# A change to a kernel

A Trainium2 kernel in Tile for eight cores. Each change is traced through the code before it is run; then its result is given, and at the end why.

## The inputs

From the reference program:

~~~python
kernel_name = 'mk_cond_seq_d2_seqx_r4_732997'
~~~

The reference program's inputs, by name, type and shape, before any split over the cores:

~~~text
x: bfloat16 [32, 256, 256]
cond_2048: bfloat16 [32, 512]
mask_BxSx1_fk1: bfloat16 [32, 256, 1]
mask_BxS_ff1: bfloat16 [32, 256]
L0_cond_ln_w: bfloat16 [256]
L0_cond_ln_b: bfloat16 [256]
L0_cond_Wq: bfloat16 [256, 256]
L0_cond_bq: bfloat16 [256]
L0_cond_Wk: bfloat16 [256, 256]
L0_cond_bk: bfloat16 [256]
L0_cond_Wv: bfloat16 [256, 256]
L0_cond_bv: bfloat16 [256]
L0_cond_W_emb: bfloat16 [512, 512]
L0_cond_b_emb: bfloat16 [512]
L0_cond_ln2_w: bfloat16 [256]
L0_cond_ln2_b: bfloat16 [256]
L0_cond_W_out: bfloat16 [256, 256]
L0_cond_b_out: bfloat16 [256]
L1_cond_norm_w: bfloat16 [256]
L1_cond_norm_b: bfloat16 [256]
L1_cond_q_w: bfloat16 [256, 256]
L1_cond_q_b: bfloat16 [256]
L1_cond_k_w: bfloat16 [256, 256]
L1_cond_k_b: bfloat16 [256]
L1_cond_v_w: bfloat16 [256, 256]
L1_cond_v_b: bfloat16 [256]
L1_cond_emb_w: bfloat16 [512, 512]
L1_cond_emb_b: bfloat16 [512]
L1_cond_sb_norm_w: bfloat16 [256]
L1_cond_sb_norm_b: bfloat16 [256]
L1_cond_out_w: bfloat16 [256, 256]
L1_cond_out_b: bfloat16 [256]
~~~

## The kernel

This version passes the check below. Parts that the changes do not touch are left out, as marked.

~~~python
import concourse.tile as tile
from concourse import mybir
from concourse.libnrt import PhysicalAddress, get_dma_mask_from_physical, logical_to_physical_core_id
from concourse.masks import make_identity
BF = mybir.dt.bfloat16
F32 = mybir.dt.float32
AF = mybir.ActivationFunctionType
ALU = mybir.AluOpType
SHARD = ("core_a", "core_b", "hbm")
EPS = 1e-5
NB = 4
L0, L1 = "L0_cond_", "L1_cond_"
SPLIT = (0,)
FILL = (0, 0, 0, 2)
LIMIT = 128 * 8 * NB * 50
OFFSETS = (0.0, 9.0, 16.0, 24.0)
PULL = 0.003
CHOICE = {}
NUDGE = {}
def input_shard_spec():
    return {
        "x": (SHARD, None, None),
        "cond_2048": (SHARD, None),
        "mask_BxSx1_fk1": (SHARD, None, None),
        "mask_BxS_ff1": (SHARD, None),
    }
class Plan:
    HOP = {"PE": 0.2, "DVE": 0.16, "ACT": 0.15, "Pool": 0.1, "SP": 0.65, "DMA": 1.5, "NET": 1.3}
    OWN = {"PE": 0.0, "DVE": 0.13, "ACT": 0.15, "Pool": 0.06, "SP": 0.0, "DMA": 0.0, "NET": 0.0}
    TICK, PHASE, WARM_COLUMNS = 3.41333, 8.66, 3060
    def __init__(self, slots):
        self.ops = []
        self.slots = dict(slots)
        self.pool_of = {}
        self.parts = {}
        self.where = {}
    def rotating(self, name, pool):
        self.pool_of[name] = (pool, "y", "s") if pool == "m" else (pool,)
    def op(self, eng, cost, fn, r=(), w=(), b=0, lag=None, base=0.0, alt=(), cols=None, warm=None, drain=0.0):
        i = len(self.ops)
        deps = set()
        for t in r:
            for wr, rd in self._touching(t):
                deps.update(wr)
        for t in w:
            for wr, rd in self._touching(t):
                deps.update(wr)
                deps.update(rd)
        for t in w:
            n, p = self._split(t)
            parts = self.parts.setdefault(n, {})
            if p is None:
                parts.clear()
            parts[p] = ([i], [])
        for t in r:
            n, p = self._split(t)
            self.parts.setdefault(n, {}).setdefault(p, ([], []))[1].append(i)
        bufs = {t[0] if isinstance(t, tuple) else t for t in (*r, *w)}
        self.ops.append(dict(eng=eng, cost=cost, fn=fn, alts=[(eng, cost, fn), *alt], deps=deps - {i}, bufs=[x for x in bufs if x in self.pool_of], cols=cost * 1200 if cols is None else cols, still=cols is not None and cols < 200, warm=warm or cost * 0.61, drain=drain, w=tuple(w), b=b, lag=lag, base=base))
        return i
    @staticmethod
    def _split(t):
        return t if isinstance(t, tuple) else (t, None)
    def _touching(self, t):
        n, p = self._split(t)
        return [v for k, v in self.parts.get(n, {}).items() if p is None or k is None or k == p]
    def lag(self, i, j):
        a = self.ops[i]
        if a["lag"] is not None:
            return a["lag"]
        return self.OWN[a["eng"]] if a["eng"] == self.ops[j]["eng"] else self.HOP[a["eng"]]
    def on_array(self, o, t, columns):
        tick = int((t + self.PHASE) / self.TICK)
        if o["still"]:
            columns[tick] = columns.get(tick, 0.0) + o["cols"]
            return t + o["cost"]
        left = 1.0
        while True:
            cost = o["cost"]
            if columns.get(tick - 1, 0.0) >= self.WARM_COLUMNS:
                cost = o["warm"] * (1.0 if columns.get(tick - 2, 0.0) >= self.WARM_COLUMNS else 0.82)
            edge = (tick + 1) * self.TICK - self.PHASE
            if t + left * cost <= edge:
                columns[tick] = columns.get(tick, 0.0) + left * o["cols"]
                return t + left * cost
            part = (edge - t) / cost
            columns[tick] = columns.get(tick, 0.0) + part * o["cols"]
            left -= part
            t = edge
            tick += 1
    def schedule(self, offsets, pull=0.0, choice=None, nudge=None):
        ops = self.ops
        n = len(ops)
        succ = [[] for _ in range(n)]
        for j, o in enumerate(ops):
            o["eng"], o["cost"], o["fn"] = o["alts"][0]
            for i in o["deps"]:
                succ[i].append(j)
        tail = [0.0] * n
        for i in range(n - 1, -1, -1):
            tail[i] = ops[i]["cost"] + max([self.lag(i, j) + tail[j] for j in succ[i] if ops[j]["b"] == ops[i]["b"]], default=0.0)
        nudge = nudge or {}
        choice = choice or {}
        key = [offsets[o["b"]] - tail[i] + o["base"] + nudge.get(i, 0.0) for i, o in enumerate(ops)]
        columns = {}
        left = [len(o["deps"]) for o in ops]
        preds = [sorted(o["deps"]) for o in ops]
        reader = {}
        gaps = {"DVE": [], "ACT": [], "Pool": []}
        scores = False
        touches, holds, free_at = {}, {}, {p: [0.0] * k for p, k in self.slots.items()}
        for o in ops:
            for x in o["bufs"]:
                touches[x] = touches.get(x, 0) + 1
        clock = {e: 0.0 for e in self.HOP}
        pending = [i for i in range(n) if not left[i]]
        order, self.end = [], {}
        def slot(x):
            best = None
            for q in self.pool_of[x]:
                m = min(free_at[q], default=float("inf"))
                if best is None or m < best[0]:
                    best = (m, q)
                if scores:
                    break
            return best
        def place(i, e, cost):
            t = 0.0
            for p in preds[i]:
                o = ops[p]
                lag = o["lag"] if o["lag"] is not None else self.OWN[e] if o["eng"] == e else self.HOP[o["eng"]]
                t = max(t, self.end[p] + lag)
            for x in ops[i]["bufs"]:
                if x not in holds:
                    t = max(t, slot(x)[0])
                elif e != "PE" and x in reader and reader[x][0] != e:
                    t = max(t, reader[x][1])
            for g0, g1 in gaps.get(e, ()):
                u = max(g0, t)
                if u + cost <= g1:
                    return u
            return max(clock[e], t)
        while pending:
            best = None
            for i in pending:
                k = choice.get(i, 0)
                e, cost, _ = ops[i]["alts"][k]
                t = place(i, e, cost)
                v = (t + pull * key[i], key[i], i, k, t)
                if best is None or v < best:
                    best = v
            _, _, i, k, t = best
            assert t < float("inf"), "no order fits the buffers"
            o = ops[i]
            o["eng"], o["cost"], o["fn"] = e, _, _ = o["alts"][k]
            for x in o["bufs"]:
                if x not in holds:
                    m, q = slot(x)
                    free_at[q].remove(m)
# ... lines 160 to 187 left out
    def emit(self):
        for i in self.schedule(OFFSETS, PULL, CHOICE, NUDGE):
            self.ops[i]["fn"]()
def kernel(tc, ins, outs):
# ... lines 192 to 199 left out
    ):
        every = [cp.tile([128, 8, 512], BF, name=f"every{b}") for b in range(NB - 1)]
        every.append([cp.tile([128, 8, 256], BF, name=f"every{NB - 1}_{t}") for t in range(2)])
        redo = [cp.tile([128, 8, 512], BF, name=f"redo{b}") for b in range(NB)]
        flags = cp.tile([128, 8, 2], F32, name="flags")
# ... lines 205 to 210 left out
def build(nc, tc, cc, ins, out, every, redo, flags, cp, pools):
    V, G, A, T, S = nc.vector, nc.gpsimd, nc.scalar, nc.tensor, nc.sync
    pid_sp = S.partition_id()
    P = Plan(dict(e=8, s=2, y=1, m=3))
    tiles = {}
    stage = [0]
    def sb(name, shape, dt=BF):
        if name not in tiles:
            tiles[name] = cp.tile(shape, dt, name=name)
        return tiles[name]
    def rot(name, pool, shape, dt):
        P.rotating(name, pool)
        key = (stage[0], name)
        def get():
            if key not in tiles:
                q = P.where.get(name, pool)
                tiles[key] = pools[q].tile(shape, dt, name="r_" + q, tag=q)
            return tiles[key]
        return get
    rank = [0]
    lanes = []
    def load(eng, dst, src, w, us=0.02, cost=0.38):
        rank[0] += 1
        e = {"SP": S, "ACT": A, "Pool": G}[eng]
        w = w if isinstance(w, list) else [w]
        r = []
        if eng != "Pool":
            r = [f"lane{lanes[-8]}"] if len(lanes) >= 8 else []
            lanes.append(rank[0])
        cost = {"SP": cost, "ACT": 0.72, "Pool": cost + 0.12}[eng]
        lag = (4.2 if eng == "Pool" else 2.13) + us - cost
        P.op(eng, cost, lambda: e.dma_start(out=dst, in_=src), r=r, w=[*w, f"lane{rank[0]}"], lag=lag, base=-20000.0 + 100.0 * rank[0])
    xs = sb("xs", [128, NB, 2, 256])
    x = [xs[:, b] for b in range(NB)]
    recips = sb("recips", [128, NB, 50], F32)
    vA, vB, vC = sb("vA", [6, 128]), sb("vB", [24, 128]), sb("vC", [14, 128])
    w = [sb(f"w{l}", [128, 2, 768]) for l in range(2)]
    wo = [sb(f"wo{l}", [128, 2, 256]) for l in range(2)]
    we = [sb(f"we{l}", [128, 4, 512]) for l in range(2)]
    rw = [sb(f"rw{l}", [128, 256]) for l in range(2)]
    rf, wf = sb("rf", [128, 256]), sb("wf", [128, 2, 768])
    orow = sb("orow", [128, 2, 256])
    ob = sb("ob", [128, 256])
    xr = [sb(f"xr_{b}", [128, 2, 256], F32) for b in range(NB)]
    ones2 = sb("ones", [128, 256])
    ones = ones2[:, 0:128]
    ident = sb("ident", [128, 128])
    bmask, bm = sb("bmask", [128, 128]), sb("bm", [128, 2, 128])
    mk = [sb(f"mk{l}", [128, NB, 2]) for l in range(2)]
    mhalf = sb("mhalf", [128, 2], F32)
    warm = sb("warm", [128, 1], F32)
    zero = sb("zero", [128, 1], F32)
    eo = sb("eo", [128, 2], F32)
    def load_x(a, e):
        load("SP", xs[:, a:e], ins["x"][a:e].rearrange("b (p j) d -> p b j d", j=2), [f"x{b}" for b in range(a, e)], 0.4 * (e - a))
    def load_rows(t, name, r0, src, eng, n=2):
        load(eng, t[r0:r0 + n, :], ins[src][:].rearrange("(c p) -> c p", p=128), (name, r0))
    def load_w(l, i, src, eng="SP"):
        load(eng, w[l][:, :, i * 256:(i + 1) * 256], ins[src][:].rearrange("(c p) n -> p c n", p=128), (f"w{l}", i), 0.38, 0.72)
    def load_k(t, name, src, eng="SP"):
        load(eng, t[:], ins[src].rearrange("(c p) n -> p c n", p=128), name, 0.38 if t.shape[1] == 2 else 1.56, 0.72)
    def load_row(l, src, eng):
        load(eng, rw[l][0:1, :], ins[src][:].unsqueeze(0), f"rw{l}")
    def load_bias(t, name, src, eng):
        load(eng, t[0:1], ins[src][:].unsqueeze(0).unsqueeze(1).to_broadcast([1, 2, 256]), name)
    P.op("DVE", 0.05, lambda: V.memset(warm[:], 0.0), w=["warm"], base=-1000)
    P.op("Pool", 1.48, lambda: None, w=["entry"], base=-30000)
    P.op("Pool", 0.05, lambda: G.memset(zero[:], 0.0), w=["zero"], base=-1000)
    P.op("Pool", 0.5, lambda: make_identity(nc, ident[:]), w=["ident"], base=-1001)
    P.op("DVE", 0.05, lambda: V.memset(mhalf[:], -0.5), w=["mhalf"], base=-1000)
    for l in range(2):
        P.op("DVE", 0.14, lambda l=l: V.memset(rw[l][:], 0.0), w=[f"rw{l}"], base=-990 + l)
    P.op("DVE", 0.14, lambda: V.memset(rf[:], 0.0), w=["rf"], base=-980)
    P.op("DVE", 0.28, lambda: V.memset(orow[:], 0.0), w=["orow0"], base=-990)
    def mk_ones():
        V.memset(ones2[:], 0.0)
        V.memset(ones2[0:1, :], 1.0)
    P.op("DVE", 0.53, mk_ones, w=["ones"], base=-900)
    def mk_bmask():
        V.memset(bmask[:], 0.0)
        for h in range(4):
            V.memset(bmask[32 * h:32 * h + 32, 32 * h:32 * h + 32], 1.0)
    P.op("DVE", 0.35, mk_bmask, w=["bmask"], base=-900)
    load_x(0, 1)
    load_rows(vA, "vA", 0, L0 + "ln_w", "ACT")
    load("Pool", vB[8:24, :], ins["cond_2048"][:].rearrange("b (k p) -> (b k) p", p=128), ("vB", 8))
    load_w(0, 1, L0 + "Wk")
    load_rows(vA, "vA", 2, L0 + "ln_b", "ACT")
    load("Pool", mk[0][:], ins["mask_BxSx1_fk1"].rearrange("b (p j) o -> p b (j o)", j=2), "mk0", 0.2, 0.64)
    load_x(1, NB)
    load_rows(vA, "vA", 4, L0 + "bq", "ACT")
    load_rows(vB, "vB", 0, L0 + "ln2_w", "Pool")
    load_w(0, 2, L0 + "Wv")
    load_w(0, 0, L0 + "Wq")
    load_row(0, L0 + "bv", "ACT")
    P.op("ACT", 1.45, lambda: A.activation(warm[:], warm[:], AF.Exp), r=["warm"], w=["warm"], base=-20000 + 100 * rank[0] + 50)
    load_rows(vB, "vB", 2, L0 + "ln2_b", "SP")
    load_rows(vB, "vB", 4, L0 + "b_emb", "SP", 4)
    load_k(we[0], "we0", L0 + "W_emb")
    load_k(wo[0], "wo0", L0 + "W_out")
    load_bias(orow, "orow0", L0 + "b_out", "SP")
    load_rows(vC, "vC", 0, L1 + "norm_w", "SP")
    load_rows(vC, "vC", 2, L1 + "norm_b", "SP")
    load_rows(vC, "vC", 12, L1 + "q_b", "SP")
    load_w(1, 0, L1 + "q_w")
    load_w(1, 1, L1 + "k_w")
    load_rows(vC, "vC", 4, L1 + "sb_norm_w", "SP")
    load_rows(vC, "vC", 6, L1 + "sb_norm_b", "SP")
    load_rows(vC, "vC", 8, L1 + "emb_b", "SP", 4)
    load_w(1, 2, L1 + "v_w")
    load("SP", mk[1][:], ins["mask_BxS_ff1"].rearrange("b (p j) -> p b j", j=2), "mk1", 0.02)
    load_row(1, L1 + "v_b", "SP")
    load_k(we[1], "we1", L1 + "emb_w")
    load_k(wo[1], "wo1", L1 + "out_w")
    load("SP", ob[:], ins[L1 + "out_b"][:].unsqueeze(0).to_broadcast([128, 256]), "ob")
    vx0 = [sb(f"vx0_{b}", [128, 2, 2, 130]) for b in range(NB)]
    vx1 = [sb(f"vx1_{b}", [128, 2, 16, 17]) for b in range(NB)]
    attx = [sb(f"attx{b}", [128, 2, 132]) for b in range(NB)]
    em = [sb(f"em{l}", [128, NB, 2], F32) for l in range(2)]
    mm = [sb(f"mm{l}", [128, NB, 2], F32) for l in range(2)]
    for l in range(2):
        mt = sb(f"mt{l}", [128, NB, 2], F32)
        P.op("Pool", 0.16, lambda l=l, mt=mt: G.tensor_scalar(mt[:], mk[l][:], 1e6, -1e6, op0=ALU.mult, op1=ALU.add), r=[f"mk{l}"], w=[f"mt{l}"])
        P.op("ACT", 0.1, lambda l=l, mt=mt: A.activation(em[l][:], mt[:], AF.Exp), r=[f"mt{l}"], w=[f"em{l}"])
        P.op("Pool", 0.16, lambda l=l: G.tensor_tensor(mm[l][:], em[l][:], mk[l][:], op=ALU.mult), r=[f"em{l}", f"mk{l}"], w=[f"mm{l}"])
    for b in range(NB):
        P.op("Pool", 0.13, lambda b=b: G.tensor_copy(vx0[b][:, :, :, 128:129].rearrange("p t g o -> p t (g o)"), em[0][:, b, :].unsqueeze(2).to_broadcast([128, 2, 2])),
             r=["em0"], w=[(f"vx0_{b}", "m")], b=b)
        P.op("Pool", 0.15, lambda b=b: G.tensor_copy(vx1[b][:, :, :, 16:17].rearrange("p t h o -> p t (h o)"), em[1][:, b, :].unsqueeze(2).to_broadcast([128, 2, 16])),
             r=["em1"], w=[(f"vx1_{b}", "m")], b=b)
    def mk_eo():
        idv = ident[:].rearrange("p (a e i) -> p e a i", e=2, i=16)
        for e in range(2):
            V.tensor_reduce(eo[:, e:e + 1], idv[:, e], axis=mybir.AxisListType.XY, op=ALU.add)
    P.op("DVE", 0.27, mk_eo, r=["ident"], w=["eo"])
    def to_cols(vt, name, n):
        c = sb("cols_" + name, [128, n], F32)
        pt = rot("pt_" + name, "m", [128, 64], BF)
        P.op("PE", 0.11, lambda: T.transpose(pt()[:, 0:n], vt[0:n, :], ident[0:n, 0:n]), r=[name, "ident"], w=["pt_" + name], cols=n)
        P.op("DVE", 0.08, lambda: V.tensor_copy(c[:], pt()[:, 0:n]), r=["pt_" + name], w=["cols_" + name])
        return c
    cA, cB, cC = to_cols(vA, "vA", 6), to_cols(vB, "vB", 24), to_cols(vC, "vC", 14)
    lnw, lnb = (cA[:, 0:2], cC[:, 0:2]), (cA[:, 2:4], cC[:, 2:4])
    lnc = ("cols_vA", "cols_vC")
    ebq = sb("ebq", [128, 2], F32)
    P.op("ACT", 0.1, lambda: A.activation(ebq[:], cA[:, 4:6], AF.Exp), r=["cols_vA"], w=["ebq"])
    for g in range(2):
        P.op("DVE", 0.165, lambda g=g: V.tensor_scalar(bm[:, g], bmask[:], ebq[:, g:g + 1], None, op0=ALU.mult), r=["bmask", "ebq"], w=[("bm", g)],
             alt=[("Pool", 0.4, lambda g=g: G.tensor_scalar(bm[:, g], bmask[:], ebq[:, g:g + 1], zero[:], op0=ALU.mult, op1=ALU.add))])
    def indicator(b):
        for g in range(2):
            G.tensor_copy(attx[b][:, g, 128:132], bm[:, g, 0:128:32])
    for b in range(NB):
        P.op("Pool", 0.26, lambda b=b: indicator(b), r=["bm"], w=[(f"attx{b}", "i")], b=b)
    lnbh = sb("lnbh", [128, 2])
    P.op("DVE", 0.07, lambda: V.tensor_copy(lnbh[:], lnb[1]), r=[lnc[1]], w=["lnbh"])
    for i in range(3):
        def on_dve(i=i):
            for c in range(2):
                V.tensor_scalar(wf[:, c, i * 256:i * 256 + 256], w[1][:, c, i * 256:i * 256 + 256], lnw[1][:, c:c + 1], None, op0=ALU.mult)
        def on_pool(i=i):
            for c in range(2):
                G.tensor_scalar(wf[:, c, i * 256:i * 256 + 256], w[1][:, c, i * 256:i * 256 + 256], lnw[1][:, c:c + 1], zero[:], op0=ALU.mult, op1=ALU.add)
        P.op("Pool", 1.06, on_pool, r=[("w1", i), lnc[1], "zero"], w=[("wf", i)], alt=[("DVE", 0.4, on_dve)])
    pr = rot("pr", "m", [128, 2, 256], F32)
    bq1 = sb("bq1", [128, 2], F32)
    def shift():
        for c in range(2):
            T.matmul(pr()[0:1, 0], lnbh[:, c:c + 1], w[1][:, c, 512:768], start=(c == 0), stop=(c == 1))
        for d in range(2):
            for c in range(2):
                T.matmul(pr()[:, 1, d:d + 1], w[1][:, c, d * 128:d * 128 + 128], lnbh[:, c:c + 1], start=(c == 0), stop=(c == 1))
    P.op("PE", 0.53, shift, r=["lnbh", ("w1", 0), ("w1", 2)], w=["pr"], cols=516)
    P.op("DVE", 0.335, lambda: V.tensor_tensor(rf[0:1, :], pr()[0:1, 0], rw[1][0:1, :], op=ALU.add), r=["pr", "rw1", "rf"], w=["rf"])
    P.op("DVE", 0.07, lambda: V.tensor_tensor(bq1[:], pr()[:, 1, 0:2], cC[:, 12:14], op=ALU.add), r=["pr", "cols_vC"], w=["bq1"])
    us, thc, scT = sb("us", [128, 16], F32), sb("thc", [128, 16], F32), sb("scT", [128, 16])
    P.op("DVE", 0.08, lambda: V.tensor_scalar(us[:], cB[:, 8:24], 0.5, None, op0=ALU.mult), r=["cols_vB"], w=["us"])
    P.op("ACT", 0.11, lambda: A.activation(thc[:], us[:], AF.Tanh), r=["us"], w=["thc"])
    P.op("DVE", 0.09, lambda: V.scalar_tensor_tensor(scT[:], thc[:], 1.0, us[:], op0=ALU.add, op1=ALU.mult), r=["us", "thc"], w=["scT"])
    emb = {}
    for l, (lw, lb, eb, dep) in enumerate(((cB[:, 0:2], cB[:, 2:4], cB[:, 4:8], "cols_vB"), (cC[:, 4:6], cC[:, 6:8], cC[:, 8:12], "cols_vC"))):
        pe = rot(f"pe{l}", "m", [128, 4, NB], F32)
        def mm_e(l=l, pe=pe):
            for m in range(4):
                for k in range(4):
                    T.matmul(pe()[:, m], we[l][:, k, m * 128:m * 128 + 128], scT[:, k:16:4], start=(k == 0), stop=(k == 3))
        P.op("PE", 0.38, mm_e, r=["scT", f"we{l}"], w=[f"pe{l}"], cols=64)
        es = sb(f"es{l}", [128, 4, NB], F32)
        P.op("DVE", 0.1, lambda l=l, pe=pe, es=es, eb=eb: V.tensor_tensor(es[:], pe()[:], eb.unsqueeze(2).to_broadcast([128, 4, NB]), op=ALU.add),
             r=[f"pe{l}", dep], w=[f"es{l}"])
        hw = sb(f"hw{l}", [128, 4], F32)
        tb = sb(f"tb{l}", [128, 2, NB], F32)
        Am, Bm = sb(f"Am{l}", [128, 2, NB], F32), sb(f"Bm{l}", [128, 2, NB], F32)
        cols = [128, 2, NB]
        def halves(hw=hw, lw=lw, lb=lb):
            G.tensor_scalar(hw[:, 0:2], lw, 0.5, 0.0, op0=ALU.mult, op1=ALU.add)
            G.tensor_scalar(hw[:, 2:4], lb, 0.5, 0.0, op0=ALU.mult, op1=ALU.add)
        P.op("Pool", 0.3, halves, r=[dep], w=[f"hw{l}"])
        P.op("DVE", 0.09, lambda hw=hw, tb=tb, es=es: V.scalar_tensor_tensor(tb[:], es[:, 0:2], 1.0, hw[:, 2:4].unsqueeze(2).to_broadcast(cols), op0=ALU.add, op1=ALU.mult),
             r=[f"es{l}", f"hw{l}"], w=[f"tb{l}"])
        P.op("DVE", 0.09, lambda hw=hw, Am=Am, es=es: V.scalar_tensor_tensor(Am[:], es[:, 0:2], 1.0, hw[:, 0:2].unsqueeze(2).to_broadcast(cols), op0=ALU.add, op1=ALU.mult),
             r=[f"es{l}", f"hw{l}"], w=[(f"AB{l}", 0)])
        P.op("DVE", 0.09, lambda Bm=Bm, tb=tb, es=es: V.scalar_tensor_tensor(Bm[:], es[:, 2:4], 0.5, tb[:], op0=ALU.mult, op1=ALU.add),
             r=[f"es{l}", f"tb{l}"], w=[(f"AB{l}", 1)])
        emb[l] = (Am, Bm)
    BOTH = (0, 1)
    HALVES = [(0,), (1,)]
    def rng(ts):
        return ts[0], ts[-1] + 1
    def layernorm(src, sname, tag, b, ts):
        st, mv = sb(f"st_{tag}", [128, 2, 6], F32), sb(f"mv_{tag}", [128, 2, 2], F32)
        ve, rs, ng = sb(f"ve_{tag}", [128, 2], F32), sb(f"rs_{tag}", [128, 2], F32), sb(f"ng_{tag}", [128, 2], F32)
        z = sb(f"z_{b}", [128, 2, 256])
        st2 = sb("st2", [128, 2, 6], F32)
        a, e = rng(ts)
        k = ts[0]
        for t in ts:
            if (tag, t) == (f"n1_{NB - 1}_1", 1) and stage[0] == 0:
                for q in range(2):
                    P.op("DVE", 0.2, lambda t=t, q=q: V.bn_stats(st2[:, q], src[:, t, q * 128:q * 128 + 128]), r=[(sname, (t, 2 * q))], w=[(f"st_{tag}", (t, q))], b=b)
                P.op("DVE", 0.08, lambda t=t: V.bn_aggr(mv[:, t], st2[:]), r=[(f"st_{tag}", (t, q)) for q in range(2)], w=[(f"mv_{tag}", t)], b=b)
                continue
            P.op("DVE", 0.335, lambda t=t: V.bn_stats(st[:, t], src[:, t]), r=[(sname, t)], w=[(f"st_{tag}", t)], b=b)
            P.op("DVE", 0.075, lambda t=t: V.bn_aggr(mv[:, t], st[:, t]), r=[(f"st_{tag}", t)], w=[(f"mv_{tag}", t)], b=b)
        P.op("DVE", 0.07, lambda: V.tensor_scalar(ve[:, a:e], mv[:, a:e, 1], EPS, None, op0=ALU.add),
             r=[(f"mv_{tag}", t) for t in ts], w=[(f"ve_{tag}", k)], b=b,
             alt=[("Pool", 0.16, lambda: G.tensor_scalar(ve[:, a:e], mv[:, a:e, 1], EPS, 0.0, op0=ALU.add, op1=ALU.add))])
        P.op("Pool", 0.35 + 0.16 * len(ts), lambda: G.tensor_tensor(rs[:, a:e], ve[:, a:e], mhalf[:, a:e], op=ALU.pow), r=[(f"ve_{tag}", k), "mhalf"], w=[(f"rs_{tag}", k)], b=b)
        for t in ts:
            def on_pool(t=t):
                G.tensor_scalar(ng[:, t:t + 1], mv[:, t, 0:1], -1.0, 0.0, op0=ALU.mult, op1=ALU.add)
                G.tensor_scalar(z[:, t], src[:, t], ng[:, t:t + 1], rs[:, t:t + 1], op0=ALU.add, op1=ALU.mult)
            def on_dve(t=t):
                V.tensor_scalar(z[:, t], src[:, t], mv[:, t, 0:1], rs[:, t:t + 1], op0=ALU.subtract, op1=ALU.mult)
            P.op("DVE", 0.256, on_dve, r=[(f"rs_{tag}", k), (f"mv_{tag}", t)] + ([(sname, t)] if (tag, stage[0]) != (f"n1_{NB - 1}_1", 0) else [(sname, (t, 0)), (sname, (t, 2))]), w=[(f"z_{b}", t)], b=b, alt=[("Pool", 0.7, on_pool)])
        return z, f"z_{b}"
    def flip(z, zname, tag, b, ts):
        pz = rot(f"pz_{tag}{ts[0]}", "m", [128, 2, 256], BF)
        def f():
            for t in ts:
                for c in range(2):
                    T.transpose(pz()[:, c, t * 128:t * 128 + 128], z[:, t, c * 128:c * 128 + 128], ident[:])
        P.op("PE", 0.215 * len(ts), f, r=[(zname, t) for t in ts] + ["ident"], w=[f"pz_{tag}{ts[0]}"], b=b)
        return pz, f"pz_{tag}{ts[0]}"
    def affine(src, sname, dst, dname, sc, bi, deps, b, ts):
        a, e = ts[0] * 128, ts[-1] * 128 + 128
        for c in range(2):
            P.op("DVE", 0.13 + (e - a) * 0.00075, lambda c=c: V.tensor_scalar(dst[:, c, a:e], src()[:, c, a:e], sc(c), bi(c), op0=ALU.mult, op1=ALU.add),
                 r=[sname, *deps], w=[(dname, (c, ts[0]))], b=b,
                 alt=[("ACT", 0.24 + (e - a) * 0.00083, lambda c=c: A.activation(dst[:, c, a:e], src()[:, c, a:e], AF.Identity, scale=sc(c), bias=bi(c)))])
        return [(dname, (c, ts[0])) for c in range(2)]
    def modulate_project(y, yname, l, b, resid, rname, dst, dname, ts, chunked=False):
        tag = f"n{l}_{b}_{ts[0]}"
        z, zn = layernorm(y, yname, tag, b, ts)
        pz, pn = flip(z, zn, tag, b, ts)
        Am, Bm = emb[l]
        a, e = ts[0] * 128, ts[-1] * 128 + 128
        m0, m1 = rng(ts)
        u, th, g = sb(f"u_{b}", [128, 2, 256]), sb(f"th_{b}", [128, 2, 256]), sb(f"g_{b}", [128, 2, 256])
        po = rot(f"po{l}_{b}_{ts[0]}", "m", [128, 2, 256], F32)
        pon = f"po{l}_{b}_{ts[0]}"
        if chunked:
            un = affine(pz, pn, u, f"u_{b}", lambda c: Am[:, c, b:b + 1], lambda c: Bm[:, c, b:b + 1], [f"AB{l}"], b, ts)
            for c in range(2):
                P.op("ACT", 0.095 + (e - a) / 1200, lambda c=c: A.activation(th[:, c, a:e], u[:, c, a:e], AF.Tanh), r=[un[c]], w=[(f"th_{b}", (ts[0], c))], b=b)
            for c in range(2):
                P.op("DVE", 0.068 + (e - a) / 960, lambda c=c: V.scalar_tensor_tensor(g[:, c, a:e], th[:, c, a:e], 1.0, u[:, c, a:e], op0=ALU.add, op1=ALU.mult),
                     r=[un[c], (f"th_{b}", (ts[0], c))], w=[(f"g_{b}", (ts[0], c))], b=b)
                def f(c=c):
                    if l == 0 and c == 0:
                        T.matmul(po()[:, m0:m1].rearrange("p t n -> p (t n)"), ones, orow[:, m0:m1].rearrange("p t n -> p (t n)"), start=True, stop=False)
                    for t in ts:
                        T.matmul(po()[:, t], g[:, c, t * 128:t * 128 + 128], wo[l][:, c], start=(l == 1 and c == 0), stop=(c == 1 and (l == 1 or t == ts[-1])))
                P.op("PE", (0.43 if l == 0 and c == 0 else 0.215) * len(ts), f, r=[(f"g_{b}", (ts[0], c)), f"wo{l}"] + (["orow0", "ones"] if l == 0 and c == 0 else []), w=[pon], b=b)
        else:
            un = affine(pz, pn, u, f"u_{b}", lambda c: Am[:, c, b:b + 1], lambda c: Bm[:, c, b:b + 1], [f"AB{l}"], b, ts)
            P.op("ACT", 0.1 + 2 * (e - a) / 1200, lambda: A.activation(th[:, :, a:e], u[:, :, a:e], AF.Tanh), r=un, w=[(f"th_{b}", ts[0])], b=b)
            def on_pool():
                G.tensor_scalar(g[:, :, a:e], th[:, :, a:e], 1.0, 0.0, op0=ALU.add, op1=ALU.add)
                G.tensor_tensor(g[:, :, a:e], g[:, :, a:e], u[:, :, a:e], op=ALU.mult)
            P.op("DVE", 0.068 + 2 * (e - a) / 960, lambda: V.scalar_tensor_tensor(g[:, :, a:e], th[:, :, a:e], 1.0, u[:, :, a:e], op0=ALU.add, op1=ALU.mult),
                 r=[*un, (f"th_{b}", ts[0])], w=[(f"g_{b}", ts[0])], b=b,
                 alt=[("Pool", 1.15 * len(ts), on_pool)])
            def f():
                if l == 0:
                    T.matmul(po()[:, m0:m1].rearrange("p t n -> p (t n)"), ones, orow[:, m0:m1].rearrange("p t n -> p (t n)"), start=True, stop=False)
                for t in ts:
                    for c in range(2):
                        T.matmul(po()[:, t], g[:, c, t * 128:t * 128 + 128], wo[l][:, c], start=(l == 1 and c == 0), stop=(c == 1 and (l == 1 or t == ts[-1])))
            P.op("PE", (0.64 if l == 0 else 0.43) * len(ts), f, r=[(f"g_{b}", ts[0]), f"wo{l}"] + (["orow0", "ones"] if l == 0 else []), w=[pon], b=b)
        P.op("DVE", 0.068 + len(ts) * 0.267, lambda: V.tensor_tensor(dst(m0, m1), po()[:, m0:m1], resid[:, m0:m1], op=ALU.add),
             r=[pon] + [(rname, t) for t in ts], w=[(dname, t) for t in ts], b=b)
    def project_T(pname, l, i, xT, xn, b):
        p = rot(pname, "m", [128, 2, 256], F32)
        wt, wn, _, _ = source(l, i)
        for dc in range(2):
            for ts in sorted({k[1] for _, k in xn}):
                whole = not any(k[1] for _, k in xn)
                a, e = (0, 256) if whole else (ts * 128, ts * 128 + 128)
                def f(dc=dc, a=a, e=e):
                    for c in range(2):
                        T.matmul(p()[:, dc, a:e], wt[:, c, i * 256 + dc * 128:i * 256 + dc * 128 + 128], xT[:, c, a:e], start=(c == 0), stop=(c == 1))
                P.op("PE", 0.43 if whole else 0.22, f, r=[n for n in xn if n[1][1] == ts] + [wn], w=[(pname, (dc, ts))], b=b)
        return p
    def source(l, i):
        return (wf, ("wf", i), rf, "rf") if l else (w[0], ("w0", i), rw[0], "rw0")
    def project(pname, l, i, xT, xn, b, bias=False):
        p = rot(pname, "m", [128, 2, 256], F32)
        wt, wn, rt, rn = source(l, i)
        def f():
            for t in range(2):
                if bias:
                    T.matmul(p()[:, t], ones, rt[:], start=True, stop=False)
                for c in range(2):
                    T.matmul(p()[:, t], xT[:, c, t * 128:t * 128 + 128], wt[:, c, i * 256:i * 256 + 256], start=(c == 0 and not bias), stop=(c == 1))
        P.op("PE", 1.28 if bias else 0.86, f, r=[*xn, wn] + [rn, "ones"] * bias, w=[pname], b=b)
        return p
# ... lines 528 to 538 left out
            P.op("DVE", 0.068 + (e - a) * 0.00103, lambda pz=pz, a=a, e=e: V.tensor_copy(xT[:, :, a:e], pz()[:, :, a:e]),
                 r=[pn], w=[(f"xT_{b}", (0, ts[0]))], b=b,
                 alt=[("ACT", 0.06 + (e - a) * 0.00167, lambda pz=pz, a=a, e=e: A.copy(xT[:, :, a:e], pz()[:, :, a:e]))])
            names.append((f"xT_{b}", (0, ts[0])))
        return xT, names
    def masked_v(pv, pn, vx, vname, mmul, b, h, l):
        def on_act():
            for t in range(2):
                A.activation(vx[:, t], pv()[:, t].rearrange("p (h l) -> p h l", h=h), AF.Copy, scale=mmul[:, b, t:t + 1])
        P.op("DVE", 0.61, lambda: V.tensor_tensor(vx, pv()[:].rearrange("p t (h l) -> p t h l", h=h),
                                                mmul[:, b].unsqueeze(2).unsqueeze(3).to_broadcast([128, 2, h, 256 // h]), op=ALU.mult),
             r=[pn, f"mm{l}"], w=[(vname, "v")], b=b, alt=[("ACT", 0.72, on_act)])
    def layer0(b, groups):
        xT, xn = normed_T(x[b], f"x{b}", 0, b, groups)
        ek, eq = sb(f"ek{b}", [128, 2, 256]), sb(f"eq{b}", [128, 2, 256])
        pk = project(f"pk0_{b}", 0, 1, xT, xn, b)
        P.op("ACT", 0.478, lambda: A.activation(ek[:], pk()[:], AF.Exp), r=[f"pk0_{b}"], w=[f"ek{b}"], b=b)
        pv = project(f"pv0_{b}", 0, 2, xT, xn, b, True)
        masked_v(pv, f"pv0_{b}", vx0[b][:, :, :, 0:128], f"vx0_{b}", mm[0], b, 2, 0)
        pq = project_T(f"pq0_{b}", 0, 0, xT, xn, b)
        P.op("ACT", 0.478, lambda: A.activation(eq[:], pq()[:], AF.Exp), r=[f"pq0_{b}"], w=[f"eq{b}"], b=b)
        layer0_mix(b, bm)
        for ts in groups:
            modulate_project(tiles[f"y_{b}"], f"y_{b}", 0, b, x[b], f"x{b}", lambda m0, m1: x1[b][:, m0:m1], f"x1_{b}", ts, b in SPLIT)
    def layer0_mix(b, mask):
        ek, eq = tiles[f"ek{b}"], tiles[f"eq{b}"]
        pa = rot(f"pa{b}", "m", [128, 2, 130], F32)
        def f():
            for g in range(2):
                for t in range(2):
                    T.matmul(pa()[:, g, 0:129], ek[:, t, g * 128:g * 128 + 128], vx0[b][:, t, g, 0:129], start=(t == 0), stop=(t == 1))
# ... lines 570 to 572 left out
        for g in range(2):
            P.op("DVE", 0.263, lambda g=g: V.scalar_tensor_tensor(attx[b][:, g, 0:128], pa()[:, g, 0:128], rk[:, g, 0:1], mask[:, g], op0=ALU.mult, op1=ALU.mult),
                 r=[f"pa{b}", "bm", ("recips", f"k{b}")], w=[(f"attx{b}", g)], b=b)
        y = sb(f"y_{b}", [128, 2, 256])
        for t in range(2):
            py = rot(f"py0_{b}_{t}", "m", [128, 2, 132], F32)
            def f(t=t, py=py):
                for g in range(2):
                    T.matmul(py()[:, g], eq[:, g, t * 128:t * 128 + 128], attx[b][:, g, :], start=True, stop=True)
# ... lines 582 to 584 left out
            P.op("DVE", 0.335, lambda t=t, py=py, rq=rq: V.tensor_tensor(
                y[:, t].rearrange("p (g h l) -> p g h l", g=2, h=4),
                py()[:, :, 0:128].rearrange("p g (h l) -> p g h l", h=4),
                rq.unsqueeze(3).to_broadcast([128, 2, 4, 32]), op=ALU.mult), r=[f"py0_{b}_{t}", ("recips", f"q{b}{t}")], w=[(f"y_{b}", t)], b=b)
    def layer1_pre(b, groups):
        xT, xn = normed_T(x1[b], f"x1_{b}", 1, b, groups)
        layer1_qkv(b, xT, xn, mm[1])
    def layer1_qkv(b, xT, xn, vmask):
# ... lines 593 to 598 left out
        for d in range(2):
            P.op("DVE", 0.335, lambda d=d: V.tensor_scalar(q0[:, d], pq()[:, d], bq1[:, d:d + 1], None, op0=ALU.add), r=[(f"pq1_{b}", (d, t)) for t in BOTH] + ["bq1"], w=[(f"q0{b}", d)], b=b,
                 alt=[("ACT", 0.45, lambda d=d: A.activation(q0[:, d], pq()[:, d], AF.Identity, bias=bq1[:, d:d + 1]))])
        for e in range(2):
            P.op("DVE", 0.263, lambda e=e: V.tensor_scalar(q[:, :, e], q0[:], eo[:, e:e + 1], None, op0=ALU.mult), r=[f"q0{b}", "eo"], w=[(f"q{b}", e)], b=b,
                 alt=[("Pool", 1.0, lambda e=e: G.tensor_scalar(q[:, :, e], q0[:], eo[:, e:e + 1], zero[:], op0=ALU.mult, op1=ALU.add))])
        pv = project(f"pv1_{b}", 1, 2, xT, xn, b, True)
        masked_v(pv, f"pv1_{b}", vx1[b][:, :, :, 0:16], f"vx1_{b}", vmask, b, 16, 1)
    ys = [sb(f"y_{b}", [128, 2, 256]) for b in range(NB)]
    kTs = [sb(f"kT{b}", [128, 2, 256]) for b in range(NB)]
    def attention(b):
        kT, q = tiles[f"kT{b}"], tiles[f"q{b}"]
        for n in range(2):
# ... lines 612 to 618 left out
                def f(s=s, j=j, n=n, dc=dc):
                    for _ in range(FILL[b]):
                        T.matmul(s()[:, 0, 0], ident[:], kT[:, dc, :], start=True, stop=True)
                    for t in range(2):
                        for r in range(2):
                            r0 = ((j % 2) * 2 + r) * 32
                            T.matmul(s()[:, r, t], kT[r0:r0 + 32, dc, t * 128:t * 128 + 128],
                                     q[r0:r0 + 32, dc, :, n * 128:n * 128 + 128], start=True, stop=True)
# ... lines 627 to 630 left out
                def f(py=py, e=e, j=j):
                    for r in range(2):
                        for o in range(2):
                            h = 4 * j + 2 * r + o
                            for t in range(2):
                                T.matmul(py()[:, h], e()[:, r, t, o], vx1[b][:, t, h, :], start=(t == 0), stop=(t == 1))
                P.op("PE", 0.2, f, r=[en, (f"vx1_{b}", "v"), (f"vx1_{b}", "m")], w=[(pyn, j), "order_av"], b=b, cols=136)
            halves = [(0, 4)] if (b, n) != (NB - 1, 1) else [(0, 2), (2, 4)]
            for j0, j1 in halves:
# ... lines 640 to 644 left out
                P.op("DVE", 0.07 + (h1 - h0) * 0.0167, lambda py=py, rq=rq, n=n, h0=h0, h1=h1: V.tensor_tensor(
                    ys[b][:, n, 16 * h0:16 * h1].rearrange("p (h l) -> p h l", l=16), py()[:, h0:h1, 0:16], rq.to_broadcast([128, h1 - h0, 16]), op=ALU.mult),
                    r=[*pj, ("recips", f"s{b}{n}{h0}")], w=[(f"y_{b}", part)], b=b)
    def keep_clock(b, after, us):
        sn = f"fill{b}"
        s = rot(sn, "s", [128, 2, 2, 256], F32)
        def f():
            for _ in range(us):
                T.matmul(s()[:, 0].rearrange("p t n -> p (t n)"), ident[:], kTs[b][:].rearrange("p c n -> p (c n)"), start=True, stop=True)
        P.op("PE", 0.4267 * us, f, r=[after], w=[sn], b=b)
    def result(b):
        def dst(m0, m1):
            if m1 - m0 == 1:
                return xo[b][m0].unsqueeze(1)
            return every[b][:, 0].rearrange("p (j d) -> p j d", j=2)
        return dst
    def post(b, ts):
        modulate_project(ys[b], f"y_{b}", 1, b, xr[b], f"xr_{b}", result(b), f"xo_{b}", ts, b == NB - 1)
# ... lines 663 to 676 left out
    def send_piece(b, name, dst, src, sem, to, us):
        P.op("Pool", 0.3, lambda: gather(dst, src, sem), r=[(f"xo_{b}", name) if name is not None else f"xo_{b}"], w=[(f"sent{b}", name)], b=b, lag=0.4)
        P.op("NET", us / 5, lambda: None, r=[(f"sent{b}", name)], w=[(f"every{b}", name)], b=b)
        def store():
            with tc.If(pid_sp == 0):
                S.dma_start(out=to, in_=dst[:])
        P.op("SP", 0.7, store, r=[(f"every{b}", name)], w=[(f"store{b}", name)], b=b)
        P.op("DMA", us, lambda: None, r=[(f"store{b}", name)], w=[(f"out{b}", name)], b=b)
    def send(b):
        send_piece(b, None, every[b], every[b][:, 0], cc.sems[b],
                   out.rearrange("(r b) (p j) d -> b p r (j d)", b=NB, j=2)[b], 2.91)
    def send_half(b, t):
        send_piece(b, t, every[b][t], every[b][t][:, 0], cc.sems[b + t],
                   out.rearrange("(r b) (p j) d -> b j p r d", b=NB, j=2)[b, t], 1.46)
# ... lines 691 to 709 left out
    def check(a, e, c):
        V.tensor_scalar(okay[:, a:e], every_r[:, a:e], 1e-30, None, op0=ALU.is_gt)
        V.scalar_tensor_tensor(okay[:, a:e], every_r[:, a:e], 1e30, okay[:, a:e], op0=ALU.is_lt, op1=ALU.mult, accum_out=mine[:, c:c + 1])
    late = [("recips", f"s{NB - 1}1{h}") for h in (0, 8)]
    early = [("recips", f"k{b}") for b in range(NB)] + [("recips", f"q{b}{t}") for b in range(NB) for t in BOTH]
# ... lines 715 to 717 left out
    def share():
        inc = cc.remote_dma_broadcast_einops(flags[:], mine[:], remote_sem=cc.sems[NB + 1], repeat="R p f -> S p R f")
        cc.wait_inc(cc.sems[NB + 1], inc, acquire=[flags[:]])
# ... lines 721 to 723 left out
    def count():
        with nc.allow_low_precision("whole numbers below 2**24"):
            V.tensor_reduce(total[:], pf()[:], axis=mybir.AxisListType.X, op=ALU.add)
    P.op("DVE", 0.1, count, r=["pf"], w=["total"], b=NB - 1)
    fast = P
    def shifted():
        nonlocal P
        stage[0] = 1
        P = Plan(dict(e=8, s=2, y=1, m=3))
# ... lines 733 to 737 left out
        def mask_rows(l, b):
            diag, rows, add = sb("diag", [128, 2, 128], F32), sb(f"mrows{l}", [128, 256], F32), sb("madd", [128, 2], F32)
            V.tensor_scalar(add[:], mk32[l][:, b], 1e6, -1e6, op0=ALU.mult, op1=ALU.add)
            for t in range(2):
                V.tensor_scalar(diag[:, t], id32[:], add[:, t:t + 1], None, op0=ALU.mult)
            pm = pools["m"].tile([128, 256], F32, name="pm", tag="m")
            T.matmul(pm[:], ones32[:], diag[:].rearrange("p t n -> p (t n)"), start=True, stop=True)
            V.tensor_copy(rows[:], pm[:])
            return rows
        def flip4(src, dst):
            pt = pools["m"].tile([128, 2, 256], BF, name="pt4", tag="m")
            for t in range(2):
                for c in range(2):
                    T.transpose(pt[:, c, t * 128:t * 128 + 128], src[:, t, c * 128:c * 128 + 128], ident[:])
            V.tensor_copy(dst[:], pt[:])
        def run():
            nonlocal P
            for o in P.ops:
                o["fn"]()
            stage[0] += 1
            P = Plan(dict(e=8, s=2, y=1, m=3))
        for g in range(2):
            V.tensor_copy(bm[:, g], bmask[:])
        for b in range(NB):
            indicator(b)
# ... lines 763 to 767 left out
        for b in range(NB):
# ... lines 769 to 786 left out
            flip4(tmp, tiles[f"eq{b}"])
            layer0_mix(b, bm)
            modulate_project(tiles[f"y_{b}"], f"y_{b}", 0, b, x[b], f"x{b}", lambda m0, m1: x1[b][:, m0:m1], f"x1_{b}", BOTH)
            xT, xn = normed_T(x1[b], f"x1_{b}", 1, b, [BOTH])
# ... lines 791 to 795 left out
            for n in range(2):
                py = pools["y"].tile([128, 16, 17], F32, name="pys", tag="y")
                for h in range(16):
                    dc, r0, o = h // 8, (h % 8) // 2 * 32, h % 2
                    ps = pools["m"].tile([128, 256], F32, name="pss", tag="m")
                    T.matmul(ps[:], q[r0:r0 + 32, dc, o, n * 128:n * 128 + 128], kT[r0:r0 + 32, dc, :], start=True, stop=True)
                    V.tensor_tensor(sh[:, 0], ps[:], rows[:], op=ALU.add)
                    V.tensor_reduce(mx[:, 0, 0:1], sh[:, 0], axis=mybir.AxisListType.X, op=ALU.max)
                    V.tensor_scalar(sh[:, 0], sh[:, 0], mx[:, 0, 0:1], None, op0=ALU.subtract)
                    A.activation(tmp[:, 0], sh[:, 0], AF.Exp)
                    pt = pools["m"].tile([128, 2, 128], BF, name="pte", tag="m")
# ... lines 807 to 812 left out
                V.reciprocal(rq[:], py[:, :, 16:17])
                V.tensor_tensor(ys[b][:, n].rearrange("p (h l) -> p h l", h=16), py[:, :, 0:16], rq[:].to_broadcast([128, 16, 16]), op=ALU.mult)
            modulate_project(ys[b], f"y_{b}", 1, b, xr[b], f"xr_{b}", lambda m0, m1: redo[b][:, 0].rearrange("p (j d) -> p j d", j=2), f"xo_{b}", BOTH)
            run()
# ... lines 817 to 821 left out
    def guarded():
        good = nc.values_load(total[0:1, 0:1], min_val=0, max_val=128 * 8 * NB * 50, skip_runtime_bounds_check_because="a count of flags")
        with tc.If(good < LIMIT, preferred_fallthrough_block=False):
            shifted()
    return fast, guarded
~~~

## The check

Each version is built for the chip and then run in the instruction-level simulator with its race detector on. The run must end, and the outputs must be finite and agree with the reference within bounds. A version can fail by a data race, a semaphore race, a deadlock, NaN or inf, wrong values, a read of memory that it has not written, or a refusal by the build. The simulator fills memory that was never written with NaN and refuses most reads of bytes that still belong to an earlier tile. Tile gives a tile its slot at its first write; tiles of one tag take their slots in the order in which the code first writes them, while other ready work may be reordered; a deadlock over slots is found when the kernel is built.

## Change 1, to the kernel above

~~~diff
--- before.py
+++ after.py
@@ -13,10 +13,10 @@
 SPLIT = (0,)
 FILL = (0, 0, 0, 2)
 LIMIT = 128 * 8 * NB * 50
-OFFSETS = (0.0, 9.0, 16.0, 24.0)
-PULL = 0.003
-CHOICE = {}
-NUDGE = {}
+OFFSETS = (0.0, 188.2, 684.8, 1109.6)
+PULL = 0.0
+CHOICE = {65: 1, 74: 1, 95: 1, 97: 1, 103: 1, 107: 1, 108: 1, 112: 1, 134: 1, 145: 1, 147: 1, 149: 1, 150: 1, 160: 1, 162: 1, 164: 1, 167: 1, 171: 1, 183: 1, 188: 1, 221: 1, 240: 1, 243: 1, 245: 1, 246: 1, 250: 1, 268: 1, 270: 1, 273: 1, 274: 1, 283: 1, 286: 1, 293: 1, 334: 1, 336: 1, 358: 1, 359: 1, 363: 1, 381: 1, 384: 1, 386: 1, 387: 1, 398: 1, 399: 1, 406: 1, 412: 1, 466: 1, 468: 1, 472: 1, 476: 1, 494: 1, 497: 1, 502: 1, 509: 1, 512: 1, 524: 1, 525: 1, 561: 1, 563: 1, 565: 1}
+NUDGE = {43: -1406.8, 44: -605.3, 45: -1100.9, 46: 768.5, 47: 639.6, 48: 805.5, 49: -1161.7, 50: 768.2, 51: -1268.2, 52: 211.1, 53: -1818.6, 54: -405.7, 55: -301.4, 56: -833.3, 57: -1121.1, 58: -1056.2, 59: -676.6, 60: 404.9, 61: -834.3, 62: -1191.3, 63: -1053.0, 64: -506.8, 65: -1036.5, 66: -1121.6, 67: -1138.1, 68: -1346.6, 69: -1765.4, 70: -2099.2, 71: -1086.6, 72: 338.7, 73: 590.5, 74: -886.0, 75: 940.1, 76: -991.1, 77: -672.7, 78: -784.7, 79: -618.0, 80: -575.3, 81: 403.4, 82: -1052.9, 83: -1414.7, 84: -527.9, 85: -655.8, 86: -528.1, 87: -1129.8, 88: -551.9, 89: 799.8, 90: -535.8, 91: -1004.7, 92: -541.9, 93: -1116.8, 94: -779.3, 95: -1364.2, 96: -1154.8, 97: -1061.5, 98: -1363.3, 99: -825.9, 100: -772.1, 101: -1106.9, 102: -1107.2, 103: -1465.3, 104: -1061.5, 105: -1034.8, 106: -1466.3, 107: -532.4, 108: -603.7, 109: 598.1, 110: -463.7, 111: -1404.1, 112: -818.9, 113: 406.5, 114: -1471.2, 115: 486.9, 116: -1333.6, 117: -465.2, 118: 597.9, 119: -682.9, 120: -1046.3, 121: -1046.7, 122: -1111.5, 123: -905.0, 124: -820.5, 125: -1177.7, 126: -677.3, 127: -975.3, 128: -926.9, 129: -927.2, 130: -915.3, 131: 535.0, 132: -988.0, 133: 1122.7, 134: -981.7, 135: -900.7, 136: -982.9, 137: 717.6, 138: -1068.7, 139: 1115.2, 140: -574.2, 141: 1043.4, 142: -985.4, 143: -975.6, 144: -821.2, 145: 540.3, 146: 537.3, 147: 279.2, 148: 1061.4, 149: 718.2, 150: -506.7, 151: -982.7, 152: 715.3, 153: 481.5, 154: 1078.0, 155: -984.4, 156: 1072.2, 157: -446.4, 158: 484.9, 159: -521.8, 160: 786.8, 161: -1369.2, 162: 767.6, 163: -1983.8, 164: 1097.8, 165: -528.8, 166: 518.5, 167: 745.2, 168: 735.2, 169: 465.7, 170: -2156.1, 171: 1151.8, 172: 843.1, 173: -1416.8, 174: -1896.6, 175: -1896.2, 176: -1995.6, 177: -2088.1, 178: 1175.9, 179: -2117.2, 180: -2184.0, 181: -1996.0, 182: -2117.4, 183: 1247.3, 184: 945.1, 185: 956.7, 186: 960.3, 187: -1896.8, 188: 432.3, 189: -1894.7, 190: 946.8, 191: -1871.7, 192: -1872.1, 193: 432.2, 194: -1699.4, 195: -1902.2, 196: 432.2, 197: -1749.6, 198: -1865.0, 199: 432.0, 200: -1767.8, 201: -437.9, 202: -631.6, 203: -1764.7, 204: 360.4, 205: -1768.2, 206: -1768.3, 207: 315.0, 208: -1359.5, 209: -1701.8, 210: 358.1, 211: -1704.3, 212: -1702.5, 213: 496.8, 214: -1301.1, 215: -294.7, 216: -376.7, 217: -578.1, 218: -470.2, 219: -340.5, 220: -334.9, 221: 1720.6, 222: 1655.1, 223: -475.4, 224: -475.6, 225: 1227.9, 226: -335.9, 227: -365.1, 228: 1073.7, 229: -218.2, 230: 1230.8, 231: -399.4, 232: -373.6, 233: 353.8, 234: 771.2, 235: -572.3, 236: -898.9, 237: -1013.9, 238: -965.4, 239: -832.5, 240: -1208.7, 241: -1341.3, 242: -761.1, 243: -1342.0, 244: -1559.6, 245: -671.0, 246: -646.8, 247: 293.5, 248: -618.2, 249: 699.1, 250: -750.1, 251: 770.6, 252: 744.4, 253: 465.7, 254: 702.3, 255: -957.3, 256: -1097.7, 257: -1164.2, 258: 909.0, 259: -1355.6, 260: -1296.8, 261: 927.3, 262: -1157.1, 263: -1103.4, 264: 234.8, 265: -1171.7, 266: -1176.9, 267: -1240.4, 268: -1583.4, 269: -1583.4, 270: 674.9, 271: 302.9, 272: 862.2, 273: -1344.2, 274: 526.0, 275: -1258.4, 276: 304.8, 277: -2180.0, 278: 709.9, 279: 296.9, 280: 397.7, 281: 271.0, 282: 768.3, 283: 686.6, 284: 820.5, 285: 538.7, 286: 611.6, 287: -2098.8, 288: 620.7, 289: 699.4, 290: 609.8, 291: -1928.1, 292: -2057.4, 293: 538.4, 294: -1951.1, 295: -1954.1, 296: -819.4, 297: -810.8, 298: -498.0, 299: 595.4, 300: -2063.1, 301: 940.3, 302: -1625.2, 303: 139.1, 304: 876.5, 305: -1754.2, 306: 274.5, 307: 1041.4, 308: -1525.4, 309: 142.2, 310: 1002.4, 311: -1758.7, 312: 313.7, 313: 1042.6, 314: -511.7, 315: -546.7, 316: -1557.6, 317: 313.3, 318: 1045.0, 319: 878.2, 320: 897.3, 321: 1038.9, 322: 1015.4, 323: 893.3, 324: 1044.4, 325: 1042.2, 326: 897.1, 327: 916.0, 328: -657.7, 329: -640.1, 330: -640.8, 331: -559.4, 332: -559.1, 333: -581.8, 334: -569.8, 335: -526.8, 336: -549.7, 337: -549.5, 338: 1547.0, 339: -563.1, 340: -850.5, 341: 785.7, 342: -575.3, 343: 347.0, 344: -620.9, 345: 370.5, 346: 180.2, 347: -1.9, 348: 1258.1, 349: -1354.1, 350: -1506.9, 351: -1349.5, 352: -1425.2, 353: -1349.6, 354: -1704.2, 355: -1339.3, 356: -1717.6, 357: -2055.8, 358: -1136.4, 359: -1638.3, 360: 281.6, 361: 99.9, 362: 389.5, 363: -1183.3, 364: 448.5, 365: 212.1, 366: -1658.5, 367: 436.0, 368: -1579.0, 369: 52.7, 370: -47.5, 371: 242.3, 372: -1036.9, 373: -197.1, 374: 403.2, 375: 378.9, 376: -186.0, 377: -1090.4, 378: 386.5, 379: -1090.6, 380: -209.0, 381: 109.7, 382: -1916.2, 383: -211.2, 384: 303.5, 385: -2789.0, 386: 75.8, 387: 476.1, 388: 481.4, 389: -94.0, 390: -2613.3, 391: 29.6, 392: -1081.7, 393: 412.8, 394: 105.7, 395: 53.2, 396: -1111.1, 397: -1032.2, 398: -908.0, 399: -1018.2, 400: -2374.3, 401: -1239.1, 402: -1089.0, 403: -986.8, 404: 547.3, 405: 548.6, 406: -963.0, 407: -2375.6, 408: -2378.6, 409: -1140.0, 410: -976.6, 411: -1019.3, 412: 846.5, 413: -2033.2, 414: -1025.2, 415: 555.6, 416: 419.2, 417: 569.7, 418: 642.3, 419: 417.5, 420: 952.8, 421: 554.7, 422: 419.0, 423: 354.7, 424: 518.8, 425: 268.4, 426: 565.5, 427: -1047.6, 428: -1019.5, 429: 536.8, 430: 308.3, 431: 360.0, 432: 661.5, 433: 305.4, 434: 587.3, 435: 491.4, 436: 273.8, 437: 590.8, 438: 953.6, 439: 304.8, 440: 353.9, 441: -1067.6, 442: -166.7, 443: -1044.6, 444: -159.4, 445: -1342.9, 446: -1351.0, 447: -988.9, 448: 239.5, 449: -1055.6, 450: -1303.0, 451: 438.7, 452: -1061.9, 453: -1056.8, 454: 443.6, 455: -1048.6, 456: 355.8, 457: -1050.2, 458: -121.9, 459: -1129.8, 460: 1025.7, 461: 1316.6, 462: -1820.5, 463: -1721.8, 464: -1516.5, 465: -1669.0, 466: -2156.5, 467: -296.9, 468: -504.3, 469: -1682.9, 470: 2.8, 471: -2170.6, 472: -2018.5, 473: -32.5, 474: -385.7, 475: -177.6, 476: -366.5, 477: -176.1, 478: -33.3, 479: -2095.0, 480: -184.5, 481: 56.1, 482: -566.9, 483: -292.0, 484: -3211.8, 485: -168.0, 486: -39.8, 487: -2953.6, 488: -513.2, 489: -391.9, 490: -36.6, 491: 44.4, 492: -367.3, 493: -285.8, 494: -1393.9, 495: -1410.2, 496: -317.3, 497: -1285.4, 498: -2665.8, 499: -318.0, 500: -1624.0, 501: -654.0, 502: -1235.5, 503: -2859.7, 504: -1603.8, 505: -1349.8, 506: -1432.2, 507: -1445.8, 508: -1402.5, 509: 478.9, 510: 539.8, 511: -1347.1, 512: 565.6, 513: 130.0, 514: -1510.0, 515: 399.0, 516: 398.5, 517: 130.3, 518: 143.1, 519: -114.2, 520: 141.0, 521: 143.2, 522: -1558.1, 523: -1482.3, 524: -1372.9, 525: -1450.7, 526: 243.8, 527: -1503.8, 528: 574.3, 529: -190.7, 530: -59.4, 531: 573.5, 532: 199.6, 533: 622.2, 534: 23.8, 535: -133.3, 536: 476.3, 537: -288.4, 538: 280.6, 539: -438.2, 540: -473.6, 541: -178.4, 542: -12.5, 543: 43.6, 544: -111.9, 545: -490.6, 546: 19.5, 547: -31.2, 548: 14.7, 549: 25.6, 550: -65.4, 551: 29.7, 552: 151.4, 553: -246.2, 554: -613.1, 555: -1473.5, 556: -185.8, 557: -140.7, 558: -47.8, 559: -78.7, 560: -121.0, 561: -546.3, 562: -648.6, 563: -675.2, 564: -8.0, 565: -362.3, 566: -243.7, 567: -480.8, 568: -446.1, 569: -139.1, 570: -470.8, 571: 0.9, 572: -263.6, 573: 149.2, 574: -223.4, 575: -1412.2, 576: 747.4, 577: 434.0, 578: -78.9, 579: -120.5, 580: -103.6, 581: 90.5, 582: -508.9, 583: -80.5, 584: -386.0, 585: -170.3, 586: -27.1, 587: -362.9, 588: -464.0, 589: -75.9, 590: -348.4, 591: -24.5, 592: -388.1, 593: -81.1, 594: -260.3, 595: -1332.2, 596: 736.7, 597: 422.4, 598: -1784.8, 599: -189.5, 600: -117.7, 601: -515.3, 602: -265.5, 603: 15.8}
 def input_shard_spec():
     return {
         "x": (SHARD, None, None),
@@ -355,7 +355,7 @@
     ebq = sb("ebq", [128, 2], F32)
     P.op("ACT", 0.1, lambda: A.activation(ebq[:], cA[:, 4:6], AF.Exp), r=["cols_vA"], w=["ebq"])
     for g in range(2):
-        P.op("DVE", 0.165, lambda g=g: V.tensor_scalar(bm[:, g], bmask[:], ebq[:, g:g + 1], None, op0=ALU.mult), r=["bmask", "ebq"], w=[("bm", g)],
+        P.op("DVE", 0.165, lambda g=g: V.tensor_scalar(bm[:, g], bmask[:], ebq[:, g:g + 1], None, op0=ALU.mult), r=["bmask", "ebq", "zero"], w=[("bm", g)],
              alt=[("Pool", 0.4, lambda g=g: G.tensor_scalar(bm[:, g], bmask[:], ebq[:, g:g + 1], zero[:], op0=ALU.mult, op1=ALU.add))])
     def indicator(b):
         for g in range(2):
~~~

### Trace

1. The diff, hunk by hunk.
 - Constants: `OFFSETS`, `PULL`, `CHOICE`, `NUDGE` alter the arguments of `self.schedule(OFFSETS, PULL, CHOICE, NUDGE)` in `emit`. They touch the emission order of all ops, the engine chosen for about sixty ops, and through `slot` the pool (m, y or s) taken by each rotating buffer requested from `m`.
 - The `bm` op gains `"zero"` in `r`. No shape, tag or semaphore changes.

2. What the order may change. In `schedule`, `left = [len(o["deps"]) for o in ops]` and `pending = [i for i in range(n) if not left[i]]` admit an op only when it has no unplaced dependency. The lines that decrement `left` are among those left out, but the diff does not touch them. So keys and nudges choose among ready ops; a nudge of -3211.8 on op 484 cannot lift it over its own producer. With `PULL` 0.0, `v = (t + pull * key[i], key[i], i, k, t)` sorts by start time and then by key, so large nudges only break ties in time.

3. Are the declared dependencies enough under a new order? Any omitted edge used to be covered only by luck. The ops that carry an engine alternative are the place to look, since a Pool alternative may read one more buffer. The Pool form of `bm` reads `zero[:]`; `zero` is written by `P.op("Pool", 0.05, lambda: G.memset(zero[:], 0.0), w=["zero"])`. The added read supplies that edge, so the memset is emitted first.

4. Other Pool alternatives. The `wf` op lists "zero" already. The q alternative, `G.tensor_scalar(q[:, :, e], q0[:], eo[:, e:e + 1], zero[:], ...)`, lists only `q0{b}` and `eo`. Can it precede the memset? The zero op has no dependencies and base -1000, on Pool near time zero, whereas q0 needs the projection with `wf`. Each `wf` op reads "zero" by its declared list, and `pq1` reads `("wf", i)` by `source(1, i)`, so q0 follows zero transitively. The path through the left-out head of `layer1_qkv` is only partly visible, but q0 reads `pq1_{b}`, written by `project_T`, whose reads contain `wn`.

5. Does `mhalf` or `eo` slip? `rs` lists "mhalf"; q lists "eo"; `eo` lists "ident". The `ve` alternative uses the immediate 0.0, as does `on_pool` in modulate. In `layernorm`, `on_pool` writes `ng`, which is private per tag and t. All reads are declared.

6. Do the choice indices reach valid alternatives? `ops[i]["alts"][k]` with k = 1 raises IndexError where an op has no alternative. Op numbers cannot be counted across the left-out lines. The early ones can be partly weighed: 65 lies in the loads and setup region. Counting: warm, entry, zero, ident, mhalf are 0 to 4, rw 5 and 6, rf 7, orow 8, ones 9, bmask 10; loads follow from 11. Loads up to the Exp number 13 (x0, vA, vB, Wk, vA, mk0, x, vA, vB, Wv, Wq, row bv), which recounted is 12: 11 to 22; Exp is 23. Then vB, vB, we0, wo0, orow, vC, vC, vC, w, w, vC, vC, vC, w, mk1, row, we1, wo1, ob are 19: 24 to 42. NUDGE begins at 43, exactly the first op after the loads.

7. Continue: masks 43 to 48, vx 49 to 56, eo 57, to_cols 58 to 63, ebq 64, bm 65 and 66. `CHOICE` 65: 1 is bm g=0 on Pool, which has an alternative. indicator 67 to 70, lnbh 71, wf 72 to 74; 74: 1 moves one wf piece to DVE, valid. Then pr, rf, bq1 75 to 77, us, thc, scT 78 to 80, and seven per layer, 81 to 94 (pe, es, halves, tb, Am, Bm are six: 81 to 92). The numbering fits the kernel.

8. Engine legality of moved ops. Among the ops that carry an alternative, the Pool forms touch `bm`, `wf`, `ve`, `z`, `g`, `q`, all SBUF; the Trainium skill's PSUM page bars GpSimd from PSUM, and no PSUM-reading op carries a Pool alternative. Values: `zero` adds nothing; `on_pool` of z uses -mean then add and mult.

9. Slot deadlock: could a new order open more tiles than slots? `slot` returns inf when `free_at[q]` is empty, and `assert t < float("inf")` guards it. Tiles of a tag are written in emission order, and `rot` consults `P.where`, so allocation follows the schedule's choice. One doubt remains: a tag's release order against PE order. The model frees a slot only after its last toucher is emitted, judging by `touches`; the release lines are left out. In this kernel, an emission where each reuse follows all prior accessors cannot cycle.

10. `shifted` rebuilds `P` and runs in op order, unaffected. Sends: order among `cc.sems` waits on Pool could vary by batch, but each has its own semaphore; `gather` is left out.

11. Forecast: a tuned schedule with the one missing edge closed. The riskiest new access is `zero[:]` on Pool for bm at op 65, closed by `r=["bmask", "ebq", "zero"]`. A pass is expected; the remaining risk is slot order in hidden lines.

Verdict before the run: it passes the check (chance of passing: 82 in 100).

### Result

The version passed the check.

## Why change 1 passed

A near version read memory that it had not written, or went out of bounds:

~~~text
concourse.bass_interp.WorkerFailure: Worker process crashed during simulation: 1 (exit code 1), 2 (exit code 1), 3 (exit code 1), 4 (exit code 1), 5 (exit code 1), 6 (exit code 1), 7 (exit code 1), 8 (exit code 1)
Worker 1 raised RuntimeError: Attempt to read data for sbuf tensor zero_153 (id: 45) accessed memory that's uninitialized
(The other workers' errors are in this exception's `raised`, and on stderr.)
~~~

From that version to this one:

~~~diff
--- before.py
+++ after.py
@@ -356,5 +356,5 @@
     P.op("ACT", 0.1, lambda: A.activation(ebq[:], cA[:, 4:6], AF.Exp), r=["cols_vA"], w=["ebq"])
     for g in range(2):
-        P.op("DVE", 0.165, lambda g=g: V.tensor_scalar(bm[:, g], bmask[:], ebq[:, g:g + 1], None, op0=ALU.mult), r=["bmask", "ebq"], w=[("bm", g)],
+        P.op("DVE", 0.165, lambda g=g: V.tensor_scalar(bm[:, g], bmask[:], ebq[:, g:g + 1], None, op0=ALU.mult), r=["bmask", "ebq", "zero"], w=[("bm", g)],
              alt=[("Pool", 0.4, lambda g=g: G.tensor_scalar(bm[:, g], bmask[:], ebq[:, g:g + 1], zero[:], op0=ALU.mult, op1=ALU.add))])
     def indicator(b):
~~~

`CHOICE` holds `65: 1`. Counting the printed `P.op` and `load` calls from 0, op 65 is the `bm` op for g = 0, so it takes its second alternative, the Pool one. Unlike the DVE form, that form reads `zero[:]`.

In `op`, dependencies are built only from the names in `r` and `w`, and `schedule` admits an op once its `deps` are placed. With `"zero"` in `r`, the edge goes to `P.op("Pool", 0.05, lambda: G.memset(zero[:], 0.0), w=["zero"], base=-1000)`, so `emit` issues the memset before op 65 under any offsets or nudges. The rule comes from the code: a chosen alternative's reads of buffers that it does not write itself must be in the op's shared `r` list, or follow their writer through another declared buffer, as the Pool form of q follows `zero` through `wf`.

The near version differs only in that list. Its message, "sbuf tensor zero_153 ... accessed memory that's uninitialized", names the buffer but not the instruction. Among the printed readers of `zero`, the `wf` ops declare it and the Pool form of q follows `wf`; op 65 is the only one left without an edge to the memset, and the repair adds that edge. Why the scheduler put it there is not shown, because part of `schedule` is left out.

The passing kernel carried the same undeclared read. `CHOICE = {}` protected it: `choice.get(i, 0)` kept `bm` on DVE.

On a chip. No chip run of this version is shown, and a pass in the simulator leaves that open.

The trace in hindsight. The forecast was right. Step 3 decided it, with step 7 fixing that `65: 1` selects the Pool form.

False in step 3: "Any omitted edge used to be covered only by luck". For `bm` it was `CHOICE = {}`, which left the Pool form unused.

False in step 4: "on Pool near time zero". The Pool `entry` op costs 1.48 and its base of -30000 puts it first; the near run then shows `zero` read before it was written.

False in step 7 before its own correction: "seven per layer, 81 to 94"; it is six, 81 to 92. Step 6 likewise first gives 13 loads up to the Exp and then corrects itself to 12.

Too wide in step 5: "All reads are declared". The Pool form of q reads `zero[:]` without declaring it, as step 4 says, and is ordered through `wf`.

Steps 4, 9 and 10 rest partly on left-out lines of `layer1_qkv`, `schedule` and `gather`. Step 10's "`cc.sems` waits on Pool" is unsupported: the one printed `cc.wait_inc`, in `share`, itself holds no engine. The pass settles the slot doubt of step 9 for this order at build, and the range of `CHOICE`.

To carry over. When a change re-tunes a schedule or switches ops to another engine's alternative, compare every buffer that the chosen alternative reads with the op's declared read list, and add the missing names.
